# A change to a kernel

A Trainium2 kernel in raw Bass. Each change is traced through the code before it is run; then its result is given, and at the end why.

## The inputs

The reference program's inputs, by name, type and shape:

~~~text
x: float32 [4, 256, 128]
ctx_1024: float32 [4, 1601, 128]
L0_attn_w_attn: float32 [384, 128]
L0_attn_b_attn: float32 [384]
L0_attn_w_proj: float32 [128, 128]
L0_attn_b_proj: float32 [128]
L0_xattn_Wq: float32 [128, 128]
L0_xattn_bq: float32 [128]
L0_xattn_Wk: float32 [128, 128]
L0_xattn_bk: float32 [128]
L0_xattn_Wv: float32 [128, 128]
L0_xattn_bv: float32 [128]
L0_xattn_Wo: float32 [128, 128]
L0_xattn_bo: float32 [128]
L0_ffn_router_w: float32 [128, 8]
L0_ffn_router_b: float32 [8]
L0_ffn_routed_w1: float32 [8, 128, 64]
L0_ffn_routed_w3: float32 [8, 128, 64]
L0_ffn_routed_w2: float32 [8, 64, 128]
L0_ffn_shared_w1: float32 [2, 128, 64]
L0_ffn_shared_w3: float32 [2, 128, 64]
L0_ffn_shared_w2: float32 [2, 64, 128]
~~~

## The kernel

This version passes the check below. Parts that the changes do not touch are left out, as marked.

~~~python
from contextlib import ExitStack
import numpy as np
import concourse.bass as bass
from concourse import mybir
F32 = mybir.dt.float32
BF16 = mybir.dt.bfloat16
ALU = mybir.AluOpType
ACT = mybir.ActivationFunctionType
AX = mybir.AxisListType
B, T, C, S = 4, 256, 128, 1601
H = 16
D = C // H
P = 128
NT = T // P
NC = -(-S // P)
LAST = S - (NC - 1) * P
G = 4
HG = H // G
NP = H // 2
E_RT, E_SH, HID = 8, 2, 64
NB = (E_RT + E_SH) * HID // P
NB_RT = E_RT * HID // P
KEEP = 50
ROUNDS = 7
DUMMY = ROUNDS * 8 - KEEP
TOP = 2
GDUMMY = 8 - TOP
SCALE = float(1.0 / np.sqrt(np.float32(D)))
EPS = 1e-5
BIG = 1.0e30
TAKEN = -3.0e38
TAKEN_BELOW = -2.0e38
PARTS = 6
HEAD_ROWS = PARTS * D
QK_ROWS = 2 * HEAD_ROWS
VH = D + 1
VROW = H * VH
ALL_ROWS = QK_ROWS + 2
W_QKV, W_PROJ, W_XQ, W_XK, W_XV, W_XO = 0, 3 * C, 4 * C, 5 * C, 6 * C, 7 * C
W_R = 8 * C
W_1 = W_R + E_RT
W_3 = W_1 + NB * P
W_2 = W_3 + NB * P
W_ALL = W_2 + NB * P
B_Q, B_XQ, B_K, B_XK = range(4)
R_V, R_PROJ, R_XV, R_XO, R_R = 0, C, 2 * C, 3 * C, 4 * C
R_ALL = 4 * C + E_RT
PIECES = [(0, 401), (401, 400), (801, 400), (1201, 400)]
KBANKS = [(0, 512), (512, 512), (1024, 512), (1536, S - 1536)]
VGROUPS = [range(0, 4), range(4, 8), range(8, 12), range(12, 13)]
class Stage:
    def __init__(self, sem, per):
        self.sem, self.per = sem, per
    def now(self, b, n=None):
        return b * self.per + (self.per if n is None else n)
    def last(self, b, n=None):
        return (b - 1) * self.per + (self.per if n is None else n)
def wait_past(eng, sem, value):
    if value > 0:
        eng.wait_ge(sem, value)
class Slots:
    def __init__(self, filled, emptied, jobs, unsignalled=()):
        self.n = len(filled)
        self.jobs = jobs
        self.index = {job: i for i, job in enumerate(jobs)}
        self.filled_sems, self.emptied_sems = filled, emptied
        assert len(self.index) == len(jobs)
        self.fills, count = {}, [0] * self.n
        for i, (step, b) in enumerate(jobs):
            count[i % self.n] += step[0] not in unsignalled
            self.fills[step, b] = count[i % self.n]
    def at(self, job, b):
        return self.index[job, b] % self.n
    def use(self, job, b):
        return self.index[job, b] // self.n + 1
    def filled(self, job, b):
        return self.filled_sems[self.at(job, b)]
    def emptied(self, job, b):
        return self.emptied_sems[self.at(job, b)]
    def wait_filled(self, eng, job, b):
        eng.wait_ge(self.filled(job, b), self.fills[job, b])
    def wait_emptied(self, eng, job, b):
        eng.wait_ge(self.emptied(job, b), self.use(job, b))
    def wait_free(self, eng, job, b):
        wait_past(eng, self.emptied(job, b), self.use(job, b) - 1)
def build(nc, x, ctxT, w_all, col_bias, row_bias, out):
    with ExitStack() as ctx:
        def sb(name, shape, dt=F32):
            return ctx.enter_context(nc.sbuf_tensor(name, shape, dt))
        def ps(name, shape):
            return ctx.enter_context(nc.psum_tensor(name, shape, F32))
        def sem(name):
            return ctx.enter_context(nc.semaphore(name))
# ... lines 94 to 105 left out
        xin = sb("xin", [P, NT, C])
        xb = sb("xb", [P, NT, C])
        ctx_sb = sb("ctx_sb", [P, S])
        stats = sb("stats", [P, 3, NT, 6])
        mv = sb("mv", [P, 3, NT, 2])
        rstd = sb("rstd", [P, 3, NT, 1])
        var_eps = sb("var_eps", [P, 3, NT, 1])
        xn = sb("xn", [P, 3, NT, C])
        xnT = sb("xnT", [P, 3, T])
        qk = [sb("qk", [P, 2, T]), sb("q2", [P, 1, T])]
        qk_part = [sb("qk_part", [P, 3, 2, T], BF16), sb("q2_part", [P, 3, 1, T], BF16)]
        Qs = sb("Qs", [P, NP, 2, T], BF16)
# ... lines 118 to 123 left out
        bias = sb("bias", [P, NT, T])
        biasT = sb("biasT", [P, 3 * P])
        junk = sb("junk", [P, 2, NT, T])
        ones = junk[:].bitcast(BF16).rearrange("p i t n -> p (i t n)")[0:2, 0:S]
        smax = sb("smax", [P, NT, H])
        sm_neg = sb("sm_neg", [H, T])
        sm_part = sb("sm_part", [H, 2, T], BF16)
        biased = sb("biased", [P, 2, HG * T])
        probs = sb("probs", [P, 4, HG * T])
        yT = {k: sb(k + "yT", [P, G, T]) for k in "sx"}
        rden = {k: sb(k + "rden", [P, NT, H]) for k in "sx"}
        yrow = {k: sb(k + "yrow", [P, NT, C]) for k in "sx"}
        ycT = {k: sb(k + "ycT", [P, T]) for k in "sx"}
        x1 = sb("x1", [P, NT, C])
        x1b = sb("x1b", [P, 2, NT, C])
        kf = sb("kf", [P, S])
        k_part = sb("k_part", [P, 3, S], BF16)
        Kx = sb("Kx", [P, NP, S], BF16)
        Qx = [sb(f"Qx{i}", [P, NP, 2, T], BF16) for i in range(2)]
        Vx = sb("Vx", [P, 2, NC * VROW + 32 - VH])
        xmax4 = sb("xmax4", [P, 2, NT, HG, 4])
        xmax = sb("xmax", [P, 2, NT, HG])
        xm_neg = sb("xm_neg", [HG, T])
        xm_part = sb("xm_part", [HG, 2, 2, T], BF16)
        x2 = sb("x2", [P, NT, C])
        logits = sb("logits", [P, NT, E_RT + GDUMMY])
        ranked = sb("ranked", [P, NT, E_RT + GDUMMY])
        best8 = sb("best8", [P, NT, 8])
        neg_best = sb("neg_best", [P, NT, 1])
        eg = sb("eg", [P, NT, E_RT])
        egm = sb("egm", [P, NT, E_RT])
        gates = sb("gates", [P, NT, E_RT])
        gsum = sb("gsum", [P, NT, 1])
        grec = sb("grec", [P, NT, 1])
        gatesT = sb("gatesT", [E_RT, T])
        en = sb("en", [P, 2, T])
        sg = sb("sg", [P, 2, T])
        h13 = sb("h13", [P, 2, 2, T])
        hT = sb("hT", [P, NB, T])
        xout = sb("xout", [P, NT, C])
        scr_q = nc.dram_tensor("scr_q", (H, D, 6, T), BF16, kind="Internal").ap()
        scr_q2 = nc.dram_tensor("scr_q2", (H, D, 6, T), BF16, kind="Internal").ap()
        scr_k = nc.dram_tensor("scr_k", (H, D, 6, T), BF16, kind="Internal").ap()
        scr_xk = [nc.dram_tensor(f"scr_xk{b}", (H, D, 6, S), BF16, kind="Internal").ap() for b in range(B)]
        p_sc = [ps(f"p_sc{i}", [P, 2, 512]) for i in range(2)]
        p_pv = ps("p_pv", [P, 512])
        p_r = [ps(f"p_r{i}", [P, 512]) for i in range(3)]
        N = G * NC
        prep = [(0, "load"), (1, ("stats", 0)), (2, ("norm", 0)), (3, "xn1T"), (5, "qk"), (15, "v"), (20, "xb")]
        prep += [(6 + i, ("split", 0, i)) for i in range(4)] + [(6 + n, ("k", n)) for n in range(4)]
        prep += [(10, "qk_write"), (12, "qk_read")] + [(10 + 3 * i, ("k_split", i)) for i in range(4)]
        prep += [(14, "score0"), (15, "ff")] + [(16 + r, ("top", r)) for r in range(ROUNDS)]
        prep += [(23, "drop"), (24, "bias"), (25, "biasT")]
        prep += [(26 + h // 2, ("smax", h)) for h in range(H)] + [(34, "smT"), (35, "sm_split"), (36, "sm_send")]
        prep += [(41 + 2 * g, ("ssum", g)) for g in range(G)]
        prep += [(38 + i, ("sscore", i)) for i in range(G * NT)] + [(39 + i, ("sexp", i)) for i in range(G * NT)]
        prep += [(22, "k_write")]
        prep += [(49 + t, ("sy", t)) for t in range(NT)] + [(51, "sycT"), (52, "sproj"), (53, ("stats", 1)),
                                                            (54, ("norm", 1)), (55, "xn2T"), (56, "q2")]
        prep += [(57 + i, ("split", 1, i)) for i in range(4)] + [(61, "q2_write"), (62, "q2_read")]
        tail = [(3 + t, ("xy", t)) for t in range(NT)] + [(5, "xycT"), (6, "xproj"), (7, ("stats", 2)),
                                                          (8, ("norm", 2)), (9, "xn3T"), (11, "router"), (12, "gate1"),
                                                          (13, "gate2"), (14, "gate3"), (15, "gatesT")]
        tail += [(16 + 2 * n, ("h13", n)) for n in range(NB)] + [(17 + 2 * n, ("en1", n)) for n in range(NB)]
        tail += [(18 + 2 * n, ("h", n)) for n in range(NB)] + [(21 + 2 * n, ("gate", n)) for n in range(NB_RT)]
        tail += [(28, "ffn"), (29, "store")]
        pieces = [("xmax", g, t, j, n) for g in range(G) for t in range(NT) for j in range(HG)
                  for n in range(len(PIECES))]
        PG = len(pieces) // G
        LEAD, TURN = PG + 10, 3
        FIRST = -(-LEAD * N // len(pieces)) + 64
        EARLY = 12
        events = []
        for b in range(B):
            t0 = N * b
            start = t0 - FIRST - (EARLY if b else 0)
            events += [(start + t, 1, step, b) for t, step in prep]
            events += [(start + (11 if b < 2 else 48) + n, 1, ("vx", n), b) for n in range(len(VGROUPS))]
            for g in range(G):
                t = t0 - N + NC * (g + 1) + 1 if b else start + 30
                events.append((t, 1, ("kx_read", g), b))
                events.append((t0 + NC * (g + 1) + 1, 1, ("keep", g), b))
            for i in range(N):
                g, c = divmod(i, NC)
                events.append((t0 + i, 1.2, ("score", g, c), b))
                events.append((t0 + i + 1, 3, ("sum", g, c), b))
            for m, piece in enumerate(pieces):
                at = lambda m: t0 + (m - LEAD) * N / len(pieces)
                events.append((int(at(m) // 1), 2, piece, b))
                if (m + 1) % PG == 0:
                    g = piece[1]
                    events.append((int(at(m) // 1), 2, ("xmax8", g), b))
                    events.append((int(at(m + TURN) // 1), 2.5, ("xmT", g), b))
            events += [(t0 + N + t, 1, step, b) for t, step in tail]
        events.sort(key=lambda e: (e[0], e[1]))
        order = [(step, b) for _, _, step, b in events]
        in_ring = {"xn1T", "xn2T", "xn3T", "qk", "v", "k", "vx", "score0", "ff", "biasT", "smax", "smT", "ssum", "sy",
                   "sycT", "sproj", "q2", "xmax", "xmT", "xy", "xycT", "xproj", "router", "gatesT", "h13", "gate", "ffn"}
        def kind(step):
            return step if isinstance(step, str) else step[0]
        ring_jobs = [(step, b) for step, b in order if kind(step) in in_ring]
        score_jobs = [(step, b) for step, b in order if kind(step) in ("sscore", "score")]
        exp_jobs = [(step, b) for step, b in order if kind(step) in ("sexp", "score")]
        stages = []
        def stage(name, per):
            stages.append(Stage(sem(name), per))
            return stages[-1]
        def slots(name, n, jobs, unsignalled=()):
            return Slots([sem(f"{name}_filled{i}") for i in range(n)], [sem(f"{name}_emptied{i}") for i in range(n)], jobs,
                         unsignalled)
        ring = slots("ring", 3, ring_jobs, unsignalled=("ssum",))
        sc = slots("scores", 2, score_jobs)
        pr = slots("probs", 4, exp_jobs)
        scores_added = stage("scores_added", G * NT)
        def wait_scores_taken(eng, job, b):
            i = sc.index[job, b] - sc.n
            if i >= 0:
                before, bb = score_jobs[i]
                if before[0] == "sscore":
                    eng.wait_ge(scores_added.sem, scores_added.now(bb, before[1] + 1))
                else:
                    pr.wait_filled(eng, before, bb)
        sums_kept = stage("sums_kept", G)
        w_in, rows_set, const_step, consts, colbs_ready, ones_set, ones_in = sem("w_in"), sem("rows_set"), sem("const_step"), sem("consts"), sem("colbs_ready"), sem("ones_set"), sem("ones_in")
        x_in, ctx_in = stage("x_in", 16), stage("ctx_in", 16)
        ln_step = [stage(f"ln{k}_step", 4) for k in range(3)]
        xn_ready = [stage(f"xn{k}_ready", 2) for k in range(3)]
        var_ready = [stage(f"var{k}_ready", 1) for k in range(3)]
        rstd_ready = [stage(f"rstd{k}_ready", 1) for k in range(3)]
        part_step = [stage("qk_part_step", 3), stage("q2_part_step", 3)]
        part_ready = [stage("qk_part_ready", 1), stage("q2_part_ready", 1)]
        sqk_written, sqk_packed = stage("sqk_written", 96), stage("sqk_packed", 48)
        q2_written, q2_packed = stage("q2_written", 48), stage("q2_packed", 32)
        top_step = stage("top_step", 4 * ROUNDS)
        drop_ready, bias_ready = stage("drop_ready", 1), stage("bias_ready", 1)
        smax_first = stage("smax_first", H)
        sm_step, sm_ready, sm_packed = stage("sm_step", 1), stage("sm_ready", 1), stage("sm_packed", 32)
        rden_ready = {k: stage(k + "rden_ready", NT) for k in "sx"}
        xb_ready, x1b_ready = stage("xb_ready", 1), stage("x1b_ready", 1)
        kpart_step, kpart_ready = stage("kpart_step", 3), stage("kpart_ready", 1)
        xk_written = stage("xk_written", 48)
        xk_packed = [stage(f"xk_packed{g}", 16) for g in range(G)]
        xmax_ready = stage("xmax_ready", G)
        xm_step, xm_ready = stage("xm_step", G), stage("xm_ready", G)
        xm_packed = [stage(f"xm_packed{g}", 32) for g in range(G)]
        gate_step, eg_ready, gates_ready = stage("gate_step", 8), stage("eg_ready", 2), stage("gates_ready", 1)
        en_ready, en1_ready = stage("en_ready", NB), stage("en1_ready", NB)
        h_step, h_ready = stage("h_step", 2 * NB), stage("h_ready", NB)
        stored = stage("stored", 16)
        block = ctx.enter_context(nc.Block())
        @block.sync
        def _(sp):
            sp.dma_start(w[:], w_all).then_inc(w_in, 16)
            sp.dma_start(colb[:], col_bias).then_inc(w_in, 16)
            sp.dma_start(rowb[:], row_bias.to_broadcast([P, R_ALL])).then_inc(w_in, 16)
            sp.wait_ge(ones_set, 1)
            for keys, n in ((Ks, T), (Kx, S)):
                sp.dma_start(keys[QK_ROWS:ALL_ROWS], ones[0:2, 0:n].unsqueeze(1).to_broadcast([2, NP, n])).then_inc(ones_in, 16)
            sp.wait_ge(rows_set, 1)
            def to_scratch(scratch, src, repeat, done):
                dst = scratch.rearrange("h d c n -> (h d) c n")
                n = src.shape[-1]
                for k, (c0, width) in enumerate(((0, 3), (3, 2), (5, 1))):
                    part = src[:, k:k + 1, :].to_broadcast([P, width, n]) if repeat else src[:, 0:width, :]
                    sp.dma_start(dst[:, c0:c0 + width, :], part).then_inc(done.sem, 16)
            def keys_from_scratch(dst, scratch, p0, p1, done):
                src = scratch.rearrange("(p s) d c n -> (s d c) p n", s=2)
                sp.dma_start(dst[0:QK_ROWS, p0:p1, :], src[:, p0:p1, :]).then_inc(done.sem, 16)
            def queries_from_scratch(dst, scratch, done):
                src = scratch.rearrange("(p s) d c n -> s (d c) p n", s=2)
                for s in range(2):
                    sp.dma_start(dst[s * HEAD_ROWS:(s + 1) * HEAD_ROWS, :, s, :], src[s]).then_inc(done.sem, 16)
            def max_rows(dst, part, p0, p1, done):
                for r in range(2):
                    row = dst[QK_ROWS + r:QK_ROWS + r + 1, p0:p1].rearrange("o p s n -> o (p s) n")
                    sp.dma_start(row, part[:, r, :]).then_inc(done.sem, 16)
            for step, b in order:
                if step == "load":
                    wait_past(sp, xn_ready[0].sem, xn_ready[0].last(b))
                    wait_past(sp, xb_ready.sem, xb_ready.last(b))
                    sp.dma_start(xin[:], x[b].rearrange("(t p) c -> p t c", p=P)).then_inc(x_in.sem, 16)
                    if b:
                        ring.wait_filled(sp, ("vx", 3), b - 1)
                    sp.dma_start(ctx_sb[:], ctxT[b]).then_inc(ctx_in.sem, 16)
                elif step == "qk_write":
                    sp.wait_ge(part_ready[0].sem, part_ready[0].now(b))
                    to_scratch(scr_q, qk_part[0][:, :, 0, :], True, sqk_written)
                    to_scratch(scr_k, qk_part[0][:, :, 1, :], False, sqk_written)
                elif step == "qk_read":
                    sp.wait_ge(sqk_written.sem, sqk_written.now(b))
                    queries_from_scratch(Qs, scr_q, sqk_packed)
                    keys_from_scratch(Ks, scr_k, 0, NP, sqk_packed)
                elif step == "k_write":
                    sp.wait_ge(kpart_ready.sem, kpart_ready.now(b))
                    to_scratch(scr_xk[b], k_part[:], False, xk_written)
                elif step[0] == "kx_read":
# ... lines 320 to 324 left out
                elif step == "sm_send":
                    sp.wait_ge(sm_ready.sem, sm_ready.now(b))
                    max_rows(Qs, sm_part, 0, NP, sm_packed)
                elif step == "q2_write":
                    sp.wait_ge(part_ready[1].sem, part_ready[1].now(b))
                    to_scratch(scr_q2, qk_part[1][:, :, 0, :], True, q2_written)
                elif step == "q2_read":
                    sp.wait_ge(q2_written.sem, q2_written.now(b))
                    sp.wait_ge(rows_set, 3)
# ... lines 334 to 345 left out
        def _(pool):
            count = [0]
            def step(ins):
                count[0] += 1
                ins.then_inc(const_step, 1)
                pool.wait_ge(const_step, count[0])
            nc.gpsimd.memset(ident[:], 0.0)
            nc.gpsimd.memset(neg_before[:], -1.0)
# ... lines 354 to 379 left out
            nc.gpsimd.affine_select(out=expert_rows[:], in_=expert_rows[:], compare_op=ALU.is_ge, fill=0.0,
                                    base=HID - 1, pattern=[[-P, NB_RT], [-1, P]],
                                    channel_multiplier=HID).then_inc(consts, 1)
            pool.wait_ge(w_in, 48)
            def row(r0):
                return rowb[:, r0:r0 + C].unsqueeze(1).to_broadcast([P, NT, C])
            for step, b in order:
                if step[0] == "stats":
                    k = step[1]
                    pool.wait_ge(ln_step[k].sem, ln_step[k].now(b))
                    nc.gpsimd.tensor_scalar(var_eps[:, k], mv[:, k, :, 1:2], EPS, None, ALU.add).then_inc(var_ready[k].sem, 1)
                    pool.wait_ge(var_ready[k].sem, var_ready[k].now(b))
                    nc.gpsimd.tensor_tensor(rstd[:, k], var_eps[:, k], minus_half[:], ALU.pow).then_inc(rstd_ready[k].sem, 1)
                elif step == "xb":
                    pool.wait_ge(x_in.sem, x_in.now(b))
                    if b:
                        ring.wait_emptied(pool, "sproj", b - 1)
                    nc.gpsimd.tensor_tensor(xb[:], xin[:], row(R_PROJ), ALU.add).then_inc(xb_ready.sem, 1)
                elif step[0] == "k_split":
                    i = step[1]
                    if i in (1, 3):
                        pool.wait_ge(kpart_step.sem, kpart_step.now(b, i))
                    if i == 1:
                        nc.gpsimd.tensor_tensor(kf[:], kf[:], k_part[:, 0, :], ALU.subtract).then_inc(kpart_step.sem, 1)
                    elif i == 3:
                        nc.gpsimd.tensor_tensor(k_part[:, 2, :], kf[:], k_part[:, 1, :],
                                                ALU.subtract).then_inc(kpart_ready.sem, 1)
                elif step == "sm_split":
                    ring.wait_emptied(pool, "smT", b)
                    nc.gpsimd.tensor_copy(sm_part[:, 0, :], sm_neg[:]).then_inc(sm_step.sem, 1)
                    pool.wait_ge(sm_step.sem, sm_step.now(b))
                    nc.gpsimd.tensor_tensor(sm_part[:, 1, :], sm_neg[:], sm_part[:, 0, :],
                                            ALU.subtract).then_inc(sm_ready.sem, 1)
                elif step == "q2":
                    ring.wait_emptied(pool, "sproj", b)
                    if b > 1:
                        ring.wait_emptied(pool, "xproj", b - 2)
                    nc.gpsimd.tensor_tensor(x1b[:, b % 2], x1[:], row(R_XO), ALU.add).then_inc(x1b_ready.sem, 1)
                elif step[0] == "xmT":
                    g = step[1]
                    ring.wait_emptied(pool, step, b)
                    if g >= 2:
                        pool.wait_ge(xm_packed[g - 2].sem, xm_packed[g - 2].now(b))
                    elif b:
                        pool.wait_ge(xm_packed[G - 2 + g].sem, xm_packed[G - 2 + g].last(b))
                    nc.gpsimd.tensor_copy(xm_part[:, g % 2, 0, :], xm_neg[:]).then_inc(xm_step.sem, 1)
                    pool.wait_ge(xm_step.sem, xm_step.now(b, g + 1))
                    nc.gpsimd.tensor_tensor(xm_part[:, g % 2, 1, :], xm_neg[:], xm_part[:, g % 2, 0, :],
                                            ALU.subtract).then_inc(xm_ready.sem, 1)
                elif step[0] == "en1":
                    n = step[1]
                    pool.wait_ge(en_ready.sem, en_ready.now(b, n + 1))
                    nc.gpsimd.tensor_scalar(en[:, n % 2], en[:, n % 2], 1.0, None, ALU.add).then_inc(en1_ready.sem, 1)
                elif step[0] == "h":
                    n = step[1]
                    k = n % 2
                    pool.wait_ge(h_step.sem, h_step.now(b, 2 * n + 1))
                    ring.wait_emptied(pool, ("h13", n), b)
                    nc.gpsimd.tensor_tensor(sg[:, k, :], h13[:, k, 0, :], sg[:, k, :], ALU.mult).then_inc(h_step.sem, 1)
                    pool.wait_ge(h_step.sem, h_step.now(b, 2 * n + 2))
                    nc.gpsimd.tensor_tensor(sg[:, k, :] if n < NB_RT else hT[:, n, :], h13[:, k, 1, :], sg[:, k, :],
                                            ALU.mult).then_inc(h_ready.sem, 1)
        @block.tensor
        def _(pe):
            pe.wait_ge(w_in, 48)
            pe.wait_ge(consts, 1)
            def turn(job, src, b):
                ring.wait_free(pe, job, b)
                for t in range(NT):
                    last = pe.transpose(p_r[ring.at(job, b)][0:src.shape[2], t * P:(t + 1) * P], src[:, t, :], ident[:])
                last.then_inc(ring.filled(job, b), 1)
            def sums(out_ps, V, probs_at, rows, g, k, lo, width, first, last_k):
                for j in range(HG):
                    v0 = k * VROW + (HG * g + j) * VH
                    mm = pe.matmul(out_ps[32 * j:32 * j + 32, lo:lo + width], V[0:rows, v0:v0 + 32],
                                   probs[0:rows, probs_at, j * width:(j + 1) * width], start=first, stop=last_k,
                                   skip_group_check=True)
                return mm
            for step, b in order:
                name = kind(step)
                o = p_r[ring.at(step, b)] if name in in_ring else None
                if name == "xn1T":
                    pe.wait_ge(xn_ready[0].sem, xn_ready[0].now(b))
                    turn(step, xn[:, 0], b)
                elif name == "qk":
                    ring.wait_emptied(pe, "xn1T", b)
                    ring.wait_free(pe, step, b)
                    for i in range(2):
                        mm = pe.matmul(o[:, i * T:(i + 1) * T], w[:, W_QKV + i * C:W_QKV + (i + 1) * C], xnT[:, 0],
                                       start=True, stop=True)
                    mm.then_inc(ring.filled(step, b), 1)
                elif name == "v":
                    ring.wait_free(pe, step, b)
                    for t in range(NT):
                        mm = pe.matmul(o[:, t * C:(t + 1) * C], xnT[:, 0, t * P:(t + 1) * P],
                                       w[:, W_QKV + 2 * C:W_QKV + 3 * C], start=True, stop=True)
                    mm.then_inc(ring.filled(step, b), 1)
                elif name == "k":
                    k0, width = KBANKS[step[1]]
                    pe.wait_ge(ctx_in.sem, ctx_in.now(b))
                    ring.wait_free(pe, step, b)
                    pe.matmul(o[:, 0:width], w[:, W_XK:W_XK + C], ctx_sb[:, k0:k0 + width],
                              start=True, stop=True).then_inc(ring.filled(step, b), 1)
                elif name == "vx":
                    ring.wait_free(pe, step, b)
                    for i, c in enumerate(VGROUPS[step[1]]):
                        rows = min(P, S - c * P)
                        mm = pe.matmul(o[0:rows, i * C:(i + 1) * C], ctx_sb[:, c * P:c * P + rows],
# ... lines 488 to 518 left out
                elif name == "sscore":
# ... lines 520 to 528 left out
                    mm.then_inc(sc.filled(step, b), 1)
                elif name == "ssum":
                    g = step[1]
                    ring.wait_free(pe, step, b)
# ... lines 533 to 540 left out
                    mm.then_inc(pr.emptied(job, b), 1)
                elif name in ("sy", "xy"):
                    t = step[1]
                    ring.wait_free(pe, step, b)
                    if name == "xy":
                        pe.wait_ge(sums_kept.sem, sums_kept.now(b))
                    else:
                        for g in range(G):
                            ring.wait_emptied(pe, ("ssum", g), b)
                    for g in range(G):
                        mm = pe.transpose(o[:, g * P:(g + 1) * P], yT[name[0]][:, g, t * P:(t + 1) * P], ident[:])
                    mm.then_inc(ring.filled(step, b), 1)
                elif name in ("sycT", "xycT"):
                    for t in range(NT):
                        ring.wait_emptied(pe, (name[0] + "y", t), b)
                    turn(step, yrow[name[0]], b)
                elif name in ("sproj", "xproj"):
                    ring.wait_emptied(pe, name[0] + "ycT", b)
                    ring.wait_free(pe, step, b)
                    w0 = W_PROJ if name == "sproj" else W_XO
                    for t in range(NT):
                        mm = pe.matmul(o[:, t * C:(t + 1) * C], ycT[name[0]][:, t * P:(t + 1) * P], w[:, w0:w0 + C],
                                       start=True, stop=True)
                    mm.then_inc(ring.filled(step, b), 1)
                elif name == "xn2T":
                    pe.wait_ge(xn_ready[1].sem, xn_ready[1].now(b))
                    turn(step, xn[:, 1], b)
                elif name == "q2":
                    ring.wait_emptied(pe, "xn2T", b)
                    ring.wait_free(pe, step, b)
                    pe.matmul(o[:, 0:T], w[:, W_XQ:W_XQ + C], xnT[:, 1], start=True,
# ... lines 572 to 619 left out
                elif name == "gatesT":
                    pe.wait_ge(gates_ready.sem, gates_ready.now(b))
                    turn(step, gates, b)
                elif name == "h13":
                    n = step[1]
                    ring.wait_free(pe, step, b)
# ... lines 626 to 635 left out
                elif name == "ffn":
                    for n in range(NB_RT):
                        ring.wait_emptied(pe, ("gate", n), b)
                    pe.wait_ge(h_ready.sem, h_ready.now(b))
                    ring.wait_free(pe, step, b)
                    for t in range(NT):
                        for n in range(NB):
                            mm = pe.matmul(o[:, t * C:(t + 1) * C], hT[:, n, t * P:(t + 1) * P],
                                           w[:, W_2 + n * P:W_2 + (n + 1) * P], start=(n == 0), stop=(n == NB - 1))
                    mm.then_inc(ring.filled(step, b), 1)
        @block.scalar
        def _(act):
            act.wait_ge(w_in, 48)
            act.wait_ge(colbs_ready, 1)
            def evacuate(dst, job, width, b, parts=P, **kw):
                ring.wait_filled(act, job, b)
                nc.scalar.activation(dst, p_r[ring.at(job, b)][0:parts, 0:width], kw.pop("func", ACT.Copy), **kw).then_inc(
                    ring.emptied(job, b), 1)
            for step, b in order:
                name = kind(step)
                if name in ("xn1T", "xn2T", "xn3T"):
                    evacuate(xnT[:, int(name[2]) - 1], step, T, b)
                elif name == "qk":
                    ring.wait_filled(act, step, b)
                    o = p_r[ring.at(step, b)]
                    nc.scalar.activation(qk[0][:, 0, :], o[:, 0:T], ACT.Identity, bias=colbs[:, B_Q:B_Q + 1], scale=SCALE)
                    nc.scalar.activation(qk[0][:, 1, :], o[:, T:2 * T], ACT.Identity,
                                         bias=colb[:, B_K:B_K + 1]).then_inc(ring.emptied(step, b), 1)
                elif name == "k":
# ... lines 665 to 679 left out
                elif name == "sexp":
# ... lines 681 to 684 left out
                    nc.scalar.activation(probs[:, pr.at(step, b), 0:HG * width], biased[:, i % 2, 0:HG * width],
                                         ACT.Exp).then_inc(pr.filled(step, b), 1)
                elif name == "ssum":
                    pr.wait_emptied(act, ("sexp", NT * step[1] + NT - 1), b)
                    nc.scalar.activation(yT["s"][:, step[1], :], p_r[ring.at(step, b)][:, 0:T],
                                         ACT.Copy).then_inc(ring.emptied(step, b), 1)
                elif name in ("sycT", "xycT"):
                    evacuate(ycT[name[0]][:], step, T, b)
                elif name == "q2":
                    evacuate(qk[1][:, 0, :], step, T, b, func=ACT.Identity, bias=colbs[:, B_XQ:B_XQ + 1], scale=SCALE)
                elif name == "xmT":
                    g = step[1]
# ... lines 697 to 716 left out
                elif name == "gatesT":
                    evacuate(gatesT[:], step, T, b, parts=E_RT)
                elif name == "h13":
                    n = step[1]
                    ring.wait_filled(act, step, b)
                    if n >= 2:
                        act.wait_ge(en1_ready.sem, en1_ready.now(b, n - 1))
                        act.wait_ge(h_ready.sem, h_ready.now(b, n - 1))
                    o = p_r[ring.at(step, b)]
                    nc.scalar.activation(en[:, n % 2, :], o[:, 0:T], ACT.Exp, scale=-1.0).then_inc(en_ready.sem, 1)
                    nc.scalar.activation(h13[:, n % 2].rearrange("p i n -> p (i n)"), o[:],
                                         ACT.Copy).then_inc(ring.emptied(step, b), 1)
        @block.vector
        def _(dve):
# ... lines 731 to 735 left out
            def heads_from(ps, r0, rows, m):
                return (ps[0:rows, 0:m * C].rearrange("p (t h d) -> p t h d", t=m, d=D),
                        rowb[0:rows, r0:r0 + C].rearrange("p (h d) -> p h d", d=D).unsqueeze(1).to_broadcast([rows, m, H, D]))
            for step, b in order:
                name = kind(step)
                o = p_r[ring.at(step, b)] if name in in_ring else None
                if name == "stats":
                    k = step[1]
                    src = (xin, x1, x2)[k]
# ... lines 745 to 747 left out
                    else:
                        ring.wait_emptied(dve, ("sproj", "xproj")[k - 1], b)
                    for t in range(NT):
                        nc.vector.bn_stats(stats[:, k, t, :], src[:, t, :]).then_inc(s.sem, 1)
                    dve.wait_ge(s.sem, s.now(b, 2))
                    for t in range(NT):
                        nc.vector.bn_aggr(mv[:, k, t, :], stats[:, k, t, :]).then_inc(s.sem, 1)
                elif name == "norm":
                    k = step[1]
                    src = (xin, x1, x2)[k]
                    dve.wait_ge(ln_step[k].sem, ln_step[k].now(b))
                    dve.wait_ge(rstd_ready[k].sem, rstd_ready[k].now(b))
                    if b:
                        ring.wait_filled(dve, ("xn1T", "xn2T", "xn3T")[k], b - 1)
                    for t in range(NT):
                        nc.vector.tensor_scalar(xn[:, k, t, :], src[:, t, :], mv[:, k, t, 0:1], rstd[:, k, t, :],
                                                ALU.subtract, ALU.mult).then_inc(xn_ready[k].sem, 1)
                elif name == "split":
                    _, k, i = step
                    s = part_step[k]
                    if i == 0:
                        ring.wait_emptied(dve, ("qk", "q2")[k], b)
                        written = (sqk_written, q2_written)[k]
                        wait_past(dve, written.sem, written.last(b))
                        nc.vector.tensor_copy(qk_part[k][:, 0], qk[k][:]).then_inc(s.sem, 1)
                        continue
                    dve.wait_ge(s.sem, s.now(b, i))
                    if i == 1:
                        nc.vector.tensor_tensor(qk[k][:], qk[k][:], qk_part[k][:, 0], ALU.subtract).then_inc(s.sem, 1)
                    elif i == 2:
                        nc.vector.tensor_copy(qk_part[k][:, 1], qk[k][:]).then_inc(s.sem, 1)
                    else:
                        nc.vector.tensor_tensor(qk_part[k][:, 2], qk[k][:], qk_part[k][:, 1],
                                                ALU.subtract).then_inc(part_ready[k].sem, 1)
                        if k == 0 and b == 0:
                            for q in Qx:
                                nc.vector.memset(q[:].bitcast(F32), 0.0).then_inc(rows_set, 1)
                elif name == "v":
                    ring.wait_filled(dve, step, b)
                    if b:
                        ring.wait_emptied(dve, ("ssum", G - 1), b - 1)
                    v, r = heads_from(o, R_V, P, NT)
                    nc.vector.tensor_tensor(Vs[:, 0:NT * VROW].rearrange("p (t h d) -> p t h d", t=NT, d=VH)[:, :, :, 0:D],
# ... lines 791 to 844 left out
                elif name == "sscore":
# ... lines 846 to 856 left out
                    nc.vector.tensor_tensor(biased[:, i % 2, 0:HG * width].rearrange("p (s q n) -> p s q n", s=2, q=2),
                                            p_sc[sc.at(step, b)][:, :, 0:2 * width].rearrange("p s (q n) -> p s q n", q=2),
                                            biasT[:, k * T:k * T + width].unsqueeze(1).unsqueeze(1).to_broadcast(four),
                                            ALU.add).then_inc(scores_added.sem, 1)
                elif name in ("sy", "xy"):
                    t, k = step[1], name[0]
                    ring.wait_filled(dve, step, b)
                    v = o[:].rearrange("p (h c) -> p h c", c=32)
                    nc.vector.reciprocal(rden[k][:, t, :], v[:, :, D]).then_inc(rden_ready[k].sem, 1)
                    dve.wait_ge(rden_ready[k].sem, rden_ready[k].now(b, t + 1))
                    nc.vector.tensor_tensor(yrow[k][:, t, :].rearrange("p (h d) -> p h d", d=D), v[:, :, 0:D],
                                            rden[k][:, t, :].unsqueeze(2).to_broadcast([P, H, D]),
                                            ALU.mult).then_inc(ring.emptied(step, b), 1)
                elif name == "sproj":
                    ring.wait_filled(dve, step, b)
                    dve.wait_ge(xb_ready.sem, xb_ready.now(b))
                    if b:
                        dve.wait_ge(x1b_ready.sem, x1b_ready.last(b))
                    nc.vector.tensor_tensor(x1[:], o[:, 0:NT * C].rearrange("p (t c) -> p t c", t=NT), xb[:],
                                            ALU.add).then_inc(ring.emptied(step, b), 1)
                elif name == "xmax":
                    _, g, t, j, n = step
                    ring.wait_filled(dve, step, b)
                    nc.vector.tensor_reduce(xmax4[:, g % 2, t, j, n:n + 1], o[:, 0:PIECES[n][1]], AX.X,
                                            ALU.max).then_inc(ring.emptied(step, b), 1)
                elif name == "xmax8":
                    g = step[1]
                    ring.wait_emptied(dve, ("xmax", g, NT - 1, HG - 1, 3), b)
                    nc.vector.tensor_reduce(xmax[:, g % 2], xmax4[:, g % 2], AX.X, ALU.max).then_inc(xmax_ready.sem, 1)
                elif name == "xproj":
                    ring.wait_filled(dve, step, b)
                    dve.wait_ge(x1b_ready.sem, x1b_ready.now(b))
                    nc.vector.tensor_tensor(x2[:], o[:, 0:NT * C].rearrange("p (t c) -> p t c", t=NT), x1b[:, b % 2],
                                            ALU.add).then_inc(ring.emptied(step, b), 1)
                elif name == "router":
                    ring.wait_filled(dve, step, b)
                    nc.vector.tensor_tensor(logits[:, :, 0:E_RT], o[:, 0:NT * E_RT].rearrange("p (t e) -> p t e", t=NT),
                                            rowb[:, R_R:R_R + E_RT].unsqueeze(1).to_broadcast([P, NT, E_RT]),
                                            ALU.add).then_inc(ring.emptied(step, b), 1)
                elif name == "gate1":
                    s = gate_step
                    ring.wait_emptied(dve, "router", b)
                    for t in range(NT):
                        nc.vector.max(best8[:, t, :], logits[:, t, :]).then_inc(s.sem, 1)
                    dve.wait_ge(s.sem, s.now(b, 2))
                    for t in range(NT):
                        nc.vector.match_replace(ranked[:, t, :], best8[:, t, :], logits[:, t, :], TAKEN).then_inc(s.sem, 1)
                    nc.vector.tensor_scalar(neg_best[:], best8[:, :, GDUMMY:GDUMMY + 1], -1.0, None, ALU.mult).then_inc(s.sem, 1)
                elif name == "gate3":
                    s = gate_step
                    dve.wait_ge(eg_ready.sem, eg_ready.now(b))
                    dve.wait_ge(s.sem, s.now(b, 5))
                    nc.vector.scalar_tensor_tensor(out=egm[:], in0=ranked[:, :, 0:E_RT], scalar=TAKEN_BELOW, in1=eg[:],
                                                   op0=ALU.is_lt, op1=ALU.mult).then_inc(s.sem, 1)
                    dve.wait_ge(s.sem, s.now(b, 6))
                    nc.vector.tensor_reduce(gsum[:], egm[:], AX.X, ALU.add).then_inc(s.sem, 1)
                    dve.wait_ge(s.sem, s.now(b, 7))
                    nc.vector.reciprocal(grec[:], gsum[:]).then_inc(s.sem, 1)
                    dve.wait_ge(s.sem, s.now(b, 8))
                    nc.vector.tensor_tensor(gates[:], egm[:], grec[:].to_broadcast([P, NT, E_RT]),
                                            ALU.mult).then_inc(gates_ready.sem, 1)
                elif name == "h":
                    n = step[1]
                    k = n % 2
                    dve.wait_ge(en1_ready.sem, en1_ready.now(b, n + 1))
                    if n >= 2:
                        ring.wait_emptied(dve, ("gate", n - 2), b)
                    nc.vector.reciprocal(sg[:, k, :], en[:, k, :]).then_inc(h_step.sem, 1)
                elif name == "gate":
                    n = step[1]
                    ring.wait_filled(dve, step, b)
                    dve.wait_ge(h_ready.sem, h_ready.now(b, n + 1))
                    nc.vector.tensor_tensor(hT[:, n, :], o[:, 0:T], sg[:, n % 2, :],
                                            ALU.mult).then_inc(ring.emptied(step, b), 1)
                elif name == "ffn":
                    ring.wait_filled(dve, step, b)
                    wait_past(dve, stored.sem, stored.last(b))
                    nc.vector.tensor_tensor(xout[:], o[:, 0:NT * C].rearrange("p (t c) -> p t c", t=NT), x2[:],
                                            ALU.add).then_inc(ring.emptied(step, b), 1)
def kernel(x, ctx_1024, L0_attn_w_attn, L0_attn_b_attn, L0_attn_w_proj, L0_attn_b_proj, L0_xattn_Wq, L0_xattn_bq,
           L0_xattn_Wk, L0_xattn_bk, L0_xattn_Wv, L0_xattn_bv, L0_xattn_Wo, L0_xattn_bo, L0_ffn_router_w,
           L0_ffn_router_b, L0_ffn_routed_w1, L0_ffn_routed_w3, L0_ffn_routed_w2, L0_ffn_shared_w1,
           L0_ffn_shared_w3, L0_ffn_shared_w2):
    import concourse.bacc as bacc
    from concourse.bass_utils import run_bass_kernel_spmd
    def wide(routed, shared):
        both = np.concatenate([np.asarray(routed), np.asarray(shared)], 0)
        return both.transpose(1, 0, 2).reshape(C, -1)
    w2 = np.concatenate([np.asarray(L0_ffn_routed_w2), np.asarray(L0_ffn_shared_w2)], 0)
    w2 = w2.reshape(NB, P, C).transpose(1, 0, 2).reshape(P, NB * C)
    b_attn = np.asarray(L0_attn_b_attn)
    arrays = {
        "x": np.asarray(x),
        "ctxT": np.asarray(ctx_1024).transpose(0, 2, 1),
        "w_all": np.concatenate([np.asarray(L0_attn_w_attn).T, np.asarray(L0_attn_w_proj).T, np.asarray(L0_xattn_Wq).T,
                                 np.asarray(L0_xattn_Wk).T, np.asarray(L0_xattn_Wv).T, np.asarray(L0_xattn_Wo).T,
                                 np.asarray(L0_ffn_router_w), wide(L0_ffn_routed_w1, L0_ffn_shared_w1),
                                 wide(L0_ffn_routed_w3, L0_ffn_shared_w3), w2], 1),
        "col_bias": np.stack([b_attn[0:C], np.asarray(L0_xattn_bq), b_attn[C:2 * C], np.asarray(L0_xattn_bk)], 1),
        "row_bias": np.concatenate([b_attn[2 * C:], np.asarray(L0_attn_b_proj), np.asarray(L0_xattn_bv),
                                    np.asarray(L0_xattn_bo), np.asarray(L0_ffn_router_b)])[None],
    }
    nc = bacc.Bacc("TRN2", target_bir_lowering=False, num_devices=1)
    arrays = {f"in_{k}": np.ascontiguousarray(v) for k, v in arrays.items()}
    args = [nc.dram_tensor(k, v.shape, mybir.dt.from_np(v.dtype), kind="ExternalInput").ap() for k, v in arrays.items()]
    args.append(nc.dram_tensor("out_x", (B, T, C), F32, kind="ExternalOutput").ap())
    build(nc, *args)
    return run_bass_kernel_spmd(nc, [arrays], core_ids=[0]).results[0]["out_x"]
~~~

## The check

Each version is built for the chip and then run in the instruction-level simulator with its race detector on. The run must end, and the outputs must be finite and agree with the reference within bounds. A version can fail by a data race, a semaphore race, a deadlock, NaN or inf, wrong values, a read of memory that it has not written, or a refusal by the build. The simulator fills memory that was never written with NaN and refuses most reads of bytes that still belong to an earlier tile.

## Change 1, to the kernel above

~~~diff
--- before.py
+++ after.py
@@ -169,22 +169,22 @@
         p_pv = ps("p_pv", [P, 512])
         p_r = [ps(f"p_r{i}", [P, 512]) for i in range(3)]
         N = G * NC
-        prep = [(0, "load"), (1, ("stats", 0)), (2, ("norm", 0)), (3, "xn1T"), (5, "qk"), (15, "v"), (20, "xb")]
+        prep = [(0, "load"), (1, ("stats", 0)), (2, ("norm", 0)), (3, "xn1T"), (5, "qk"), (15, "v"), (21, "xb")]
         prep += [(6 + i, ("split", 0, i)) for i in range(4)] + [(6 + n, ("k", n)) for n in range(4)]
         prep += [(10, "qk_write"), (12, "qk_read")] + [(10 + 3 * i, ("k_split", i)) for i in range(4)]
         prep += [(14, "score0"), (15, "ff")] + [(16 + r, ("top", r)) for r in range(ROUNDS)]
         prep += [(23, "drop"), (24, "bias"), (25, "biasT")]
         prep += [(26 + h // 2, ("smax", h)) for h in range(H)] + [(34, "smT"), (35, "sm_split"), (36, "sm_send")]
-        prep += [(41 + 2 * g, ("ssum", g)) for g in range(G)]
+        prep += [(42 + 2 * g, ("ssum", g)) for g in range(G)]
         prep += [(38 + i, ("sscore", i)) for i in range(G * NT)] + [(39 + i, ("sexp", i)) for i in range(G * NT)]
         prep += [(22, "k_write")]
-        prep += [(49 + t, ("sy", t)) for t in range(NT)] + [(51, "sycT"), (52, "sproj"), (53, ("stats", 1)),
-                                                            (54, ("norm", 1)), (55, "xn2T"), (56, "q2")]
-        prep += [(57 + i, ("split", 1, i)) for i in range(4)] + [(61, "q2_write"), (62, "q2_read")]
+        prep += [(50 + t, ("sy", t)) for t in range(NT)] + [(52, "sycT"), (53, "sproj"), (54, ("stats", 1)),
+                                                            (55, ("norm", 1)), (56, "xn2T"), (57, "q2")]
+        prep += [(58 + i, ("split", 1, i)) for i in range(4)] + [(62, "q2_write"), (63, "q2_read")]
         tail = [(3 + t, ("xy", t)) for t in range(NT)] + [(5, "xycT"), (6, "xproj"), (7, ("stats", 2)),
                                                           (8, ("norm", 2)), (9, "xn3T"), (11, "router"), (12, "gate1"),
                                                           (13, "gate2"), (14, "gate3"), (15, "gatesT")]
-        tail += [(16 + 2 * n, ("h13", n)) for n in range(NB)] + [(17 + 2 * n, ("en1", n)) for n in range(NB)]
+        tail += [(16 + 2 * n, ("h13", n)) for n in range(NB)] + [(16 + 2 * n, ("en1", n)) for n in range(NB)]
         tail += [(18 + 2 * n, ("h", n)) for n in range(NB)] + [(21 + 2 * n, ("gate", n)) for n in range(NB_RT)]
         tail += [(28, "ffn"), (29, "store")]
         pieces = [("xmax", g, t, j, n) for g in range(G) for t in range(NT) for j in range(HG)
~~~

### Trace

1. The diff, in order.
- Hunk line 1: `"xb"` moves from 20 to 21 (buffers `xb`, `xin`; semaphore `xb_ready`).
- `ssum` moves from 41+2g to 42+2g (ring banks, `probs` slots, `yT["s"]`).
- `sy` through `q2_read` each move one later (`yrow`, `x1`, `x1b`, `qk[1]`, `scr_q2`).
- `en1` moves from 17+2n to 16+2n (`en`, `en1_ready`, and its place in the Pool stream).
- No shape or operand changes.

2. `xb`. With N = 52, FIRST = 18+64 = 82, and EARLY = 12, let T = t0 of batch b-1. For b>0, start = T-42. `xb` then sits at T-21, and `sproj` of b-1 at T-41. The next load is at T+10. Its waits name earlier steps, so this closes.

3. Does the later `ssum` starve the four `probs` slots? For b = 1, around T the exponent jobs run s0 to s2, s3, score0, s4, score1, s5, score2, s6, score3, s7, score4, score5. There score1 reuses s2's slot, which `ssum` 1 empties, now at T+2, after score1 at T+1. So ACT waits for a later PE step.
PE between the two has pieces (evacuated by DVE) and sum0, which needs score0, already ahead on ACT. PE score2 needs score1 filled, but priority 1.2 puts it after `ssum` 1.

4. The same question for s6 (T+3), which needs s4 emptied by `ssum` 2 at T+4, and for score5 (T+5), which needs s6 emptied by `ssum` 3 at T+6. PE's score3 and sum2 need score2, which is ahead of s6 on ACT. PE's score5 and sum4 need score3 and score4, ahead of score5. `xproj` at T+6 needs `xycT`, evacuated at T+5 priority 1, before score5. No cycle shows in the printed lines; the interior of `ssum` is left out.

5. `sy` to `q2_read`. `ssum` 3 is at T+6 and `sy` at T+8, which waits `ring.wait_emptied(pe, ("ssum", g), b)`. For b = 0, `q2_read` lands at -82+63 = -19, and the first piece at floor(-17.06) = -18. The order holds.

6. `en1`. NB = 5. At tail time 16+2n the stable sort gives h13(n), en1(n), h(n-1). Pool formerly ran en1(0), h(0), en1(1), h(1); now it runs en1(0), en1(1), h(0), en1(2), h(1), and so on. Deadlock? en1(n) waits `en_ready` n+1, from ACT h13(n), which needs en1(n-2) and h(n-2), both earlier. None.

7. Is `en` overwritten too soon? ACT waits `h_ready.now(b, n - 1)`, so h(n-2), and through it the reciprocal, has finished. Closed.

8. Is `h_step` still counted in one order? DVE h(n) does `nc.vector.reciprocal(sg[:, k, :], en[:, k, :]).then_inc(h_step.sem, 1)`. Pool h(n) waits 2n+1, multiplies into `sg` with an increment, then does `pool.wait_ge(h_step.sem, h_step.now(b, 2 * n + 2))`. Two engines increment one semaphore.
DVE h(n+1) is held only by `en1_ready` n+2 and, from n+1 = 2 on, by gate(n-1), which needs `h_ready` n, i.e. Pool h(n-1).
Formerly en1(n+1) followed h(n) on Pool, past its wait for 2n+2, so the next reciprocal came after the first multiply. That order is gone.

9. First trip, b = 0: Pool finishes en1(0) and en1(1), so `en1_ready` = 2. DVE h(0) takes `h_step` to 1. DVE h(1) has n = 1, no gate wait, and `en1_ready` 2 is met, so its reciprocal may take `h_step` to 2 while Pool's first multiply of h(0) is running. Pool's wait for 2 can then be met by DVE's increment or by its own.
Middle, n = 2: en1(3) precedes h(2); DVE h(3) needs gate(1), hence h(1) only; the wait for 6 is equally ambiguous. Last, n = 4: no h(5) follows, so that wait is sound within the batch.

10. Consequence: the second multiply reads `sg[:, 0, :]` that the first may still be writing. The Trainium skill's GPSIMD page says a completion gates whatever waits on the semaphore and does not hold back the next Pool instruction, so nothing else guarantees the write has landed.

11. Weighing: the `probs` reorder appears to survive. The `h_step` ambiguity exists in every batch from h(0) on. The semaphore fault comes before the `sg` hazard it allows, so a semaphore race is the forecast, with a data race on `sg` as second.

Verdict before the run: it fails with a semaphore race (chance of passing: 4 in 100).

### Result

The version failed with a semaphore race.

~~~text
SemaphoreRace: DVE (I-6869) increments semaphore 179:h_step from 2 to 3 and is not ordered after Pool (I-423)'s wait for it >= 2, which can be met by Pool (I-421) (incremented it to 2) and also by this update: on hardware the wait may pass after either.
~~~

## Trying a fix

Steps 8 and 9 found it: I-421 is Pool's first `sg` multiply of `h`(0), I-423 its wait for 2, I-6869 DVE's reciprocal of `h`(1), landing here as 3. Separate counts for reciprocals and multiplies cure this while keeping the earlier `en1`.

~~~diff
--- before.py
+++ after.py
@@ -269,5 +269,5 @@
         gate_step, eg_ready, gates_ready = stage("gate_step", 8), stage("eg_ready", 2), stage("gates_ready", 1)
         en_ready, en1_ready = stage("en_ready", NB), stage("en1_ready", NB)
-        h_step, h_ready = stage("h_step", 2 * NB), stage("h_ready", NB)
+        h_step, h_mul, h_ready = stage("h_step", NB), stage("h_mul", NB), stage("h_ready", NB)
         stored = stage("stored", 16)
         block = ctx.enter_context(nc.Block())
@@ -434,8 +434,8 @@
                     n = step[1]
                     k = n % 2
-                    pool.wait_ge(h_step.sem, h_step.now(b, 2 * n + 1))
+                    pool.wait_ge(h_step.sem, h_step.now(b, n + 1))
                     ring.wait_emptied(pool, ("h13", n), b)
-                    nc.gpsimd.tensor_tensor(sg[:, k, :], h13[:, k, 0, :], sg[:, k, :], ALU.mult).then_inc(h_step.sem, 1)
-                    pool.wait_ge(h_step.sem, h_step.now(b, 2 * n + 2))
+                    nc.gpsimd.tensor_tensor(sg[:, k, :], h13[:, k, 0, :], sg[:, k, :], ALU.mult).then_inc(h_mul.sem, 1)
+                    pool.wait_ge(h_mul.sem, h_mul.now(b, n + 1))
                     nc.gpsimd.tensor_tensor(sg[:, k, :] if n < NB_RT else hT[:, n, :], h13[:, k, 1, :], sg[:, k, :],
                                             ALU.mult).then_inc(h_ready.sem, 1)
~~~

Each count now has one incrementing engine, with NB increments a batch: DVE on `h_step`, Pool on `h_mul`. A later reciprocal can no longer meet the wait for a multiply, and it follows the reciprocals that an earlier wait counted. Slot reuse in `sg` stays behind `gate`(n-2), and `h13` behind `h_ready`. One more semaphore is used, with numbers near 180 of 256. A left-out use of `h_step` or a fault in the moved `ssum` steps remains a small risk. Chance of passing: 90 in 100.

The patched version passed the check.

The run confirms that no race remains between the two counts and that the left-out lines need no old `h_step` total; the patched version was not run on a chip. The patch cures the fault: each wait on `h_step` or `h_mul` now has one incrementing engine. It gives up no part of the change, since `en1` stays at 16+2n, and costs one semaphore. The forecast's `gate`(n-2) guard holds for n of 2 and more.

## Why change 1 failed

The rule, a settled point of the check: for a wait for at least a count, an increment that it did not count, but that can also meet it, must be ordered after the wait or after the increments it counted. Before the change `en1`(n+1) stood behind Pool's wait in `h`(n), and so did the reciprocal.

On a chip (not run), DVE's increment could release the second multiply early. The GPSIMD page says that a core goes on after its own share and that completion means the data has landed in SBUF. Here each core rereads `sg` partitions it wrote itself, so harm is unclear.

The trace in hindsight. The forecast was right, and for the right cause; steps 8 and 9 decided it.

Step 2 is false in one number, though its conclusion stands. Recounted: start = T+52-82-12 = T-42, so `xb` is at T-21. `sproj` of b-1 is at T-82+53 = T-29 for b-1 = 0 and at T-94+53 = T-41 for a later one, so step 2's T-41 holds for b-1 > 0 only.

Steps 3 and 4 rest partly on the left-out interior of `ssum`. The patched version keeps the moved `ssum` and passed, so the run bears out that no deadlock follows. Step 10's `sg` hazard is gone from the patched version, where only Pool's own multiply can meet that wait.

To carry over. When a schedule edit moves a step, check each wait for at least a count that the move can touch: an increment that the wait did not count, but that can also meet it, must still be ordered after the wait or after the increments it counted. Here only the old place of `en1`(n+1) behind the wait gave that order.
